# A change to a kernel

A Trainium2 kernel in raw Bass. Each change is traced through the code before it is run; then its result is given, and at the end why.

## The inputs

From the reference program:

~~~python
kernel_name = 'mk_dlrm_tower_d1_rec_r8_6b3d88'
~~~

The reference program's inputs, by name, type and shape:

~~~text
r_dense_features: float32 [512, 128]
ids: int32 [512, 26]
tbl_0: float32 [125000, 128]
tbl_1: float32 [1000, 128]
tbl_2: float32 [12500, 128]
tbl_3: float32 [1250, 128]
tbl_4: float32 [1250, 128]
tbl_5: float32 [1000, 128]
tbl_6: float32 [1000, 128]
tbl_7: float32 [1000, 128]
tbl_8: float32 [1250, 128]
tbl_9: float32 [1250, 128]
tbl_10: float32 [1250, 128]
tbl_11: float32 [1000, 128]
tbl_12: float32 [1000, 128]
tbl_13: float32 [12500, 128]
tbl_14: float32 [1000, 128]
tbl_15: float32 [1000, 128]
tbl_16: float32 [1250, 128]
tbl_17: float32 [1250, 128]
tbl_18: float32 [12500, 128]
tbl_19: float32 [12500, 128]
tbl_20: float32 [12500, 128]
tbl_21: float32 [12500, 128]
tbl_22: float32 [1000, 128]
tbl_23: float32 [1000, 128]
tbl_24: float32 [1000, 128]
tbl_25: float32 [1000, 128]
W_top1: float32 [479, 512]
b_top1: float32 [512]
W_top2: float32 [512, 256]
b_top2: float32 [256]
W_top3: float32 [256, 1]
~~~

## The kernel

This version passes the check below. Parts that the changes do not touch are left out, as marked.

~~~python
import concourse.bass as bass
from concourse import mybir
from contextlib import ExitStack
N_TABLES = 26
CHUNKS = 8
SELECTED = 12
def dlrm_tower_kernel(nc, ids, ids_rows, dense, sel_tables, tables, second, w1, w2, b2, w3, out):
    f32, f32r, i32 = mybir.dt.float32, mybir.dt.float32r, mybir.dt.int32
    ACT, ALU = mybir.ActivationFunctionType, mybir.AluOpType
    P = 128
    T = ids.shape[1]
    S = len(sel_tables)
    F = S + 1 + len(tables)
    M = len(tables)
    RP = sel_tables[0].shape[0] // CHUNKS
    R = F // 2
    Q = 4
    SLOT = 32
    SB = P // Q
    U = 4
    HB = SB // U
    NS = R + 1
    NK = -(-NS // Q)
    NG = -(-M // Q)
    H1, H2 = w1.shape[2], w2.shape[2]
    C1 = H1 // P
    HH, CH = H1 // 2, C1 // 2
    BP = T * P
    TB = 4
    BY_DMA = 3
    IB = 3
    HT = 4
    RB = 2
    GB = 3
    WS = 2
    WARM = 6
    WV = -(-(NK + 1) // WS)
    LEAD = RP - RP % 16
    table_parts = [slice(0, LEAD), slice(LEAD, RP)]
    HALF = CHUNKS * P // 2
    steps = [tuple(range(i, min(i + 2, S))) for i in range(0, S, 2)]
    NSTEP = len(steps)
    def step_of(i):
        return [n for n in range(NSTEP) if i in steps[n]][0]
    def group(q):
        return range(Q * q, min(Q * q + Q, M))
    def moved(t):
        return (t, "moved", None)
    groups = [(t, q) for t in (0, 1) for q in range(NG)]
    AFTER = [max(0, min(n - 1, NG)) for n in range(NSTEP + 1)]
    turns = groups + [moved(0)]
    for t in range(1, T - 1):
        turns += [(t + 1, 0), (t + 1, 1), (t - 1, None), (t + 1, 2), moved(t)] + [(t + 1, q) for q in range(3, NG)]
    turns += [(T - 2, None), moved(T - 1), (T - 1, 0, None), (T - 1, 1, None)]
    HN = BP // 2
    LAST = NSTEP - 1
    def turns_after(n):
        return turns[AFTER[n]:AFTER[n + 1]]
    BESIDE = turns.index(moved(0))
    bank_of = [4 + n % 2 if n < BESIDE else 3 + (n - BESIDE) % 3 for n in range(len(turns))]
    def user_before(n):
        return max([m for m in range(n) if bank_of[m] == bank_of[n]], default=None)
    def by_act(n):
        return n < AFTER[-1] or (turns[n][-1] is not None and turns[n][1] < 2)
    def act_turns(n):
        return len([m for m in range(n) if by_act(m)])
    def dve_turns(n):
        return n - act_turns(n)
    def loads(i):
        return sum(len(table_parts) if n < S else 1 for n in range(i % TB, i + 1, TB))
    def piece(i):
        return slice(WS * (i - S - 1), min(WS * (i - S), NK + 1))
    def by_dve(n, c):
        return (CHUNKS - 1) * n + c + 1
    def used(n, c):
        return CHUNKS * n + c + 1
    with ExitStack() as ctx:
        def sb(name, shape, dt=f32):
            return ctx.enter_context(nc.sbuf_tensor(name, shape, dt))
        def sem(name):
            return ctx.enter_context(nc.semaphore(name))
        ids_sb = sb("ids_sb", [P, T, M], i32)
        ids_short_rows = nc.dram_tensor("ids_short_rows", [S, BP], mybir.dt.int16).ap()
        ident = sb("ident", [P, P])
        ident_r = sb("ident_r", [S, S], f32r)
        rows = sb("rows", [P, RB, M, P])
# ... lines 87 to 102 left out
        picked = [sb(f"picked{i}", [P, NK, Q, SB]) for i in range(2)]
        sampled = [ids_bc[i][:, 0, :].rearrange("p (k n) -> p k n", k=NK) for i in range(2)]
        pairs_hi = [sb(f"pairs_hi{i}", [P, NK, P], f32r) for i in range(2)]
        ids_f = pairs_hi[0][0:S].rearrange("p k n -> p (k n)")
        pairs_lo = [sb(f"pairs_lo{i}", [P, NK, P], f32r) for i in range(2)]
        w1_room = onehots[:].rearrange("p c e n -> p (c e n)")
        def w1_piece(v, part):
            w = H1 * len(range(NK + 1)[piece(S + 1 + v)])
            return w1_room[:, 2 * WS * H1 * v + w * part:2 * WS * H1 * v + w * (part + 1)]
        def w1_at(part, k, cols=slice(0, H1)):
            return w1_piece(k // WS, part).rearrange("p (k n) -> p k n", n=H1)[:, k % WS, cols]
        w2_hi = sb("w2_hi", [P, C1, H2], f32r)
# ... lines 115 to 131 left out
        banks = ctx.enter_context(nc.psum_tensor("banks", [P, 8, H1], f32))
        l1_ps, l2_ps = banks[:, 6, :], banks[:, 7, :]
        l2_last = banks[:, 1, :]
        def bank(n, k):
            return banks[:, 2 * (n % 2) + k, :]
        def tr_ps(n):
            return banks[:, bank_of[n], :].rearrange("p (c n) -> p c n", n=P)
        def gram_ps(u):
            n = u % 2 if u < U else (u - U) % GB
            return banks[:, n, 0:HB * SLOT].rearrange("p (i g) -> p i g", g=SLOT)
        def user_of_gram_bank_before(u):
            return u - 2 if u < U + 2 else None if u == U + 2 else u - GB
        def l1_half(e):
            return l1_ps[:, 0:HH] if e == 0 else banks[:, 0, 0:HH]
        def tab_part(i, part):
            return (tab_lo if part else tab_hi)[i % HT][0:RP, :, :]
        def onehot(n, c):
            return onehots[0:RP, c, 0:len(steps[n]), :]
        def ids_of(n):
            return (ids_bc[n % 2] if n < BY_DMA else ids_bc_h[n % IB])[:, 0:len(steps[n]), :]
        def landed(n):
            return 16 * sum(len(steps[m]) for m in range(n, BY_DMA - 1, -IB))
# ... lines 154 to 182 left out
        zeroed = sem("zeroed")
        ident_ready = sem("ident_ready")
        pads_ready = sem("pads_ready")
        transposed = sem("transposed")
        turn_by_act = sem("turn_by_act")
        turn_by_dve = sem("turn_by_dve")
        dense_copied = sem("dense_copied")
        dense_hi_ready = sem("dense_hi_ready")
        dense_lo_ready = sem("dense_lo_ready")
        bias_hi_ready = sem("bias_hi_ready")
        bias_ready = sem("bias_ready")
        lower_ready = sem("lower_ready")
        ones_ready = sem("ones_ready")
        gram_done = sem("gram_done")
        second_ready = sem("second_ready")
        picked_by_act = sem("picked_by_act")
        picked_by_dve = sem("picked_by_dve")
        sampled_ready = sem("sampled_ready")
        pairs_hi_ready = sem("pairs_hi_ready")
        pairs_lo_ready = sem("pairs_lo_ready")
        layer1_done = sem("layer1_done")
        h1_ready = sem("h1_ready")
        layer2_done = sem("layer2_done")
        h1T_hi_ready = sem("h1T_hi_ready")
        sums_biased = sem("sums_biased")
        y_ready = sem("y_ready")
        y_turned = sem("y_turned")
        y_rows_ready = sem("y_rows_ready")
        stored = sem("stored")
        def turn_views(t, q):
            w = len(group(q))
            src = tr_ps(turns.index((t, q)))[:, 0:w, :].rearrange("p f n -> p n f")
            dst = feats[:, t, :, :, S + 1 + Q * q:S + 1 + Q * q + w].rearrange("p i s f -> p (i s) f")
            return src, dst
        def picked_views(t, h, which):
            src = gram_ps(U * t + h)[:, :, R * which:R * which + NS].rearrange("p i g -> p g i")
            dst = picked[t % 2][:, :, :, HB * h:HB * (h + 1)]
            return src, dst.rearrange("p k j i -> p (k j) i")[:, 0:NS, :]
        def moved_view(t):
            return tr_ps(turns.index(moved(t)))
        block = ctx.enter_context(nc.Block())
        @block.sync
        def _(sp):
            sp.dma_start(ids_i, ids_rows).then_inc(ids_rows_loaded, 16)
            for i in range(S + WV + 1):
                if i >= TB:
                    sp.wait_ge(lo_ready, i - TB + 1)
                if i < S:
                    src = sel_tables[i].rearrange("(p c) d -> p (c d)", c=CHUNKS)
                    if i == 0:
                        part = table_parts[0]
                        sp.dma_start(stage[0][part, 0:HALF], src[part, 0:HALF]).then_inc(half_loaded, 16)
                        sp.dma_start(stage[0][part, HALF:], src[part, HALF:]).then_inc(stage_loaded[0], 16)
                    else:
                        for part in table_parts:
                            sp.dma_start(stage[i % TB][part, :], src[part, :]).then_inc(stage_loaded[i % TB], 16)
                else:
                    src = w2 if i == S else w1[:, piece(i), :]
                    src = src.rearrange("p c n -> p (c n)")
                    sp.dma_start(stage[i % TB][:, 0:src.shape[1]], src).then_inc(stage_loaded[i % TB], 16)
                if i == 1:
                    sp.wait_ge(ids_short, 1)
# ... lines 245 to 257 left out
        def _(pool):
            nc.gpsimd.memset(ident[:], 0.0).then_inc(zeroed, 1)
            pool.wait_ge(zeroed, 1)
            nc.gpsimd.affine_select(out=ident[:], in_=ident[:], compare_op=ALU.not_equal, fill=1.0, base=0,
# ... lines 262 to 265 left out
            for t in range(T):
                for m in range(M):
                    if t >= RB and m % Q == 0:
                        pool.wait_ge(transposed, turns.index((t - RB, m // Q)) + 1)
                    nc.gpsimd.indirect_dma_start(
                        out=rows[:, t % RB, m, :], out_offset=None, in_=tables[m],
# ... lines 272 to 274 left out
        def _(pe):
            def warm_up(count):
                for _ in range(count):
                    nc.tensor.transpose(banks[:, 4, 0:P], ident[:], ident[:])
            def spread_ids(n):
                if n == 0:
                    pe.wait_ge(ids_float, 1)
                    pe.wait_ge(ident_r_ready, 1)
                else:
                    pe.wait_ge(ids_copied, n)
                if n == 1:
                    pe.wait_ge(second_ids_copied, 1)
                for k, i in enumerate(steps[n]):
                    last = nc.tensor.matmul(banks[:, 6 + k, :], ident_r[:, i:i + 1].to_broadcast([S, P]), ids_f,
                                            start=True, stop=True)
                last.then_inc(ids_spread, 1)
            def select_first():
                for k, part in ((0, 0), (0, 1), (1, 0), (1, 1)):
# ... lines 293 to 300 left out
                    for c in range(CHUNKS):
# ... lines 302 to 309 left out
                        if (k, part) == (1, 1):
                            last.then_inc(onehot_used, 1)
            def select_step(n):
                pe.wait_ge(hi_ready, steps[n][-1] + 1)
# ... lines 314 to 316 left out
                for c in range(CHUNKS):
# ... lines 318 to 321 left out
                    for k, i in enumerate(steps[n]):
                        for part in (0, 1):
                            last = nc.tensor.matmul(bank(n, k), tab_part(i, part)[:, c, :], onehots[0:RP, c, k, :],
                                                    start=(c == 0 and part == 0),
                                                    stop=(c == CHUNKS - 1 and part == 1))
                    last.then_inc(onehot_used, 1)
            def select_half(e, chunks=slice(0, CHUNKS)):
                n, cols = LAST, slice(HN * e, HN * (e + 1))
                if e == 0:
# ... lines 331 to 333 left out
                for c in range(CHUNKS)[chunks]:
# ... lines 335 to 340 left out
                    for k, i in enumerate(steps[n]):
                        for part in (0, 1):
                            last = nc.tensor.matmul(bank(n, k)[:, cols], tab_part(i, part)[:, c, :],
                                                    onehots[0:RP, c, k, cols], start=(c == 0 and part == 0),
                                                    stop=(c == CHUNKS - 1 and part == 1))
                    last.then_inc(onehot_used if e == 0 else second_used, 1)
            def free_turn(n):
                before = user_before(n)
                if before is None:
                    if bank_of[n] == 3:
                        pe.wait_ge(selected_copied, NSTEP + 1)
                elif by_act(before):
                    pe.wait_ge(turn_by_act, act_turns(before + 1))
                else:
                    pe.wait_ge(turn_by_dve, dve_turns(before + 1))
            def transpose_group(t, q):
                n = turns.index((t, q))
                pe.wait_ge(gathered[t][q], 16 * len(group(q)))
                free_turn(n)
                for c, m in enumerate(group(q)):
                    last = nc.tensor.transpose(tr_ps(n)[:, c, :], rows[:, t % RB, m, :], ident[:])
                last.then_inc(transposed, 1)
            def gram(t, h):
                u = U * t + h
# ... lines 365 to 367 left out
                if h == 0:
                    turned = [turns.index((t, q)) for q in range(NG)]
                    pe.wait_ge(turn_by_act, max(act_turns(n + 1) for n in turned if by_act(n)))
                    if t >= 1:
                        pe.wait_ge(turn_by_dve, max(dve_turns(n + 1) for n in turned if not by_act(n)))
                before = user_of_gram_bank_before(u)
                if before is None:
                    pe.wait_ge(selected_copied, NSTEP + 1)
                elif before >= 0:
                    pe.wait_ge(picked_by_dve, before + 1)
                for i in range(HB):
                    for s in range(Q):
                        x = feats[:, t, HB * h + i, s, 0:F]
                        last = nc.tensor.matmul(gram_ps(u)[SLOT * s:SLOT * s + F, i, 0:F], x, x, start=True, stop=True)
                last.then_inc(gram_done, 1)
            def move_picked(t):
                n = turns.index(moved(t))
                pe.wait_ge(sampled_ready, t + 1)
                free_turn(n)
                for k in range(NK):
                    last = nc.tensor.transpose(tr_ps(n)[:, k, :], sampled[t % 2][:, k, :], ident[:])
                last.then_inc(transposed, 1)
            def dense_products(t, acc, cols):
                nc.tensor.matmul(acc, dense_hi[:, t, :], w1_at(0, 0, cols), start=True, stop=False)
                nc.tensor.matmul(acc, dense_hi[:, t, :], w1_at(1, 0, cols), start=False, stop=False)
                nc.tensor.matmul(acc, dense_lo[:, t, :], w1_at(0, 0, cols), start=False, stop=False)
            def layer1_dense(t):
                if t == 0:
                    pe.wait_ge(ids_copied, BY_DMA)
                    pe.wait_ge(dense_lo_ready, 1)
                    pe.wait_ge(lo_ready, S + 2)
                else:
                    pe.wait_ge(h1_ready, t)
                dense_products(t, l1_ps, slice(0, H1))
            def layer1_hi(t, ks):
                pe.wait_ge(pairs_hi_ready, t + 1)
                for k in ks:
                    if t == 0:
                        pe.wait_ge(lo_ready, S + k // WS + 2)
                    x = pairs_hi[t % 2][:, k - 1, :]
                    nc.tensor.matmul(l1_ps, x, w1_at(0, k), start=False, stop=False)
                    nc.tensor.matmul(l1_ps, x, w1_at(1, k), start=False, stop=False)
            def layer1_lo(t):
                pe.wait_ge(turn_by_dve, dve_turns(turns.index(moved(t)) + 1))
                for k in range(1, NK + 1):
                    last = nc.tensor.matmul(l1_ps, pairs_lo[t % 2][:, k - 1, :], w1_at(0, k), start=False,
                                            stop=(k == NK))
                last.then_inc(layer1_done, 1)
            def transpose_hidden(t):
                n = turns.index((t, None))
                pe.wait_ge(h1_ready, t + 1)
                free_turn(n)
                for c in range(C1):
                    last = nc.tensor.transpose(tr_ps(n)[:, c, :], h1[t % 2][:, P * c:P * (c + 1)], ident[:])
                last.then_inc(transposed, 1)
            def layer2_start(t, acc):
                if t == 0:
                    pe.wait_ge(ids_copied, BY_DMA)
                    pe.wait_ge(lo_ready, S + 1)
                elif t < T - 1:
                    pe.wait_ge(sums_biased, t)
                else:
                    pe.wait_ge(bias_ready, 1)
                    pe.wait_ge(ones_ready, 1)
                    pe.wait_ge(picked_by_dve, U * t + 3)
                    nc.tensor.matmul(acc, ones[:], b2_rows[:], start=True, stop=False)
            def layer2_hi(t, acc, pieces=range(C1)):
                pe.wait_ge(h1T_hi_ready, t + (1 if pieces[0] == 0 else 2))
                for c in pieces:
                    nc.tensor.matmul(acc, h1T_hi[t % 2][:, c, :], w2_hi[:, c, :], start=(t < T - 1 and c == 0),
                                     stop=False)
                    nc.tensor.matmul(acc, h1T_hi[t % 2][:, c, :], w2_lo[:, c, :], start=False, stop=False)
            def layer2_lo(t, acc, pieces=range(C1)):
                n = turns.index((t, None) if t < T - 1 else (t, 0 if pieces[0] == 0 else 1, None))
                pe.wait_ge(turn_by_dve, dve_turns(n + 1))
                for c in pieces:
                    last = nc.tensor.matmul(acc, h1T_lo[t % 2][:, c, :], w2_hi[:, c, :], start=False,
                                            stop=(c == C1 - 1))
                if pieces[-1] == C1 - 1:
                    last.then_inc(layer2_done, 1)
            def layer2(t):
                layer2_start(t, l2_ps[:, 0:H2])
                layer2_hi(t, l2_ps[:, 0:H2])
                layer2_lo(t, l2_ps[:, 0:H2])
            def last_layer1_dense():
                pe.wait_ge(h1_ready, T - 1)
                dense_products(T - 1, l1_half(0), slice(0, HH))
                pe.wait_ge(picked_by_dve, U * (T - 1) + 2)
                dense_products(T - 1, l1_half(1), slice(HH, H1))
            def last_layer1_hi(e):
                pe.wait_ge(pairs_hi_ready, T)
                cols = slice(HH * e, HH * (e + 1))
                for k in range(1, NK + 1):
                    x = pairs_hi[(T - 1) % 2][:, k - 1, :]
                    nc.tensor.matmul(l1_half(e), x, w1_at(0, k, cols), start=False, stop=False)
                    nc.tensor.matmul(l1_half(e), x, w1_at(1, k, cols), start=False, stop=False)
            def last_layer1_lo(e):
                pe.wait_ge(turn_by_dve, dve_turns(turns.index(moved(T - 1)) + 1))
                cols = slice(HH * e, HH * (e + 1))
                for k in range(1, NK + 1):
                    last = nc.tensor.matmul(l1_half(e), pairs_lo[(T - 1) % 2][:, k - 1, :], w1_at(0, k, cols),
                                            start=False, stop=(k == NK))
                last.then_inc(layer1_done, 1)
            def last_transpose_hidden(e):
                n = turns.index((T - 1, e, None))
                pe.wait_ge(h1_ready, T + e)
                free_turn(n)
                for c in range(CH):
                    at = HH * e + P * c
                    last = nc.tensor.transpose(tr_ps(n)[:, c, :], h1[(T - 1) % 2][:, at:at + P], ident[:])
                last.then_inc(transposed, 1)
            pe.wait_ge(ident_ready, 1)
            warm_up(WARM)
            spread_ids(0)
            warm_up(WARM)
            for n in range(NSTEP):
# ... lines 484 to 494 left out
            transpose_group(1, 1)
            select_half(1, slice(0, 2))
            gram(0, 0)
            select_half(1, slice(2, 4))
            gram(0, 1)
            select_half(1, slice(4, 5))
            transpose_group(1, 2)
            gram(0, 2)
            select_half(1, slice(5, 6))
            transpose_group(1, 3)
            gram(0, 3)
            select_half(1, slice(6, CHUNKS))
            layer1_dense(0)
            for t in range(1, T):
                if t == 1:
                    move_picked(0)
                gram(t, 0)
                if t == 1:
                    transpose_group(2, 0)
                layer1_hi(t - 1, range(1, 3))
                gram(t, 1)
                layer1_hi(t - 1, range(3, NK + 1))
                gram(t, 2)
                layer1_lo(t - 1)
                gram(t, 3)
                if t == T - 1:
                    break
                if t >= 2:
                    transpose_group(t + 1, 0)
                transpose_group(t + 1, 1)
                transpose_hidden(t - 1)
                transpose_group(t + 1, 2)
                move_picked(t)
                layer1_dense(t)
                layer2_start(t - 1, l2_ps[:, 0:H2])
                layer2_hi(t - 1, l2_ps[:, 0:H2])
                for q in range(3, NG):
                    transpose_group(t + 1, q)
                layer2_lo(t - 1, l2_ps[:, 0:H2])
            transpose_hidden(T - 2)
            last_layer1_dense()
            layer2_start(T - 2, l2_ps[:, 0:H2])
            move_picked(T - 1)
            layer2_hi(T - 2, l2_ps[:, 0:H2])
            last_layer1_hi(0)
            last_layer1_lo(0)
            last_layer1_hi(1)
            last_transpose_hidden(0)
            last_layer1_lo(1)
            layer2_lo(T - 2, l2_ps[:, 0:H2])
            last_transpose_hidden(1)
            layer2_start(T - 1, l2_last[:, 0:H2])
            layer2_hi(T - 1, l2_last[:, 0:H2], range(0, CH))
            layer2_lo(T - 1, l2_last[:, 0:H2], range(0, CH))
            layer2_hi(T - 1, l2_last[:, 0:H2], range(CH, C1))
            layer2_lo(T - 1, l2_last[:, 0:H2], range(CH, C1))
            pe.wait_ge(y_ready, T)
            nc.tensor.matmul(l1_ps[0:T, 0:P], y[:], ident[:], start=True, stop=True).then_inc(y_turned, 1)
        @block.scalar
        def _(act):
            def copy_ids(n):
                act.wait_ge(ids_spread, n + 1)
                if n >= 2:
                    act.wait_ge(onehot_by_dve, by_dve(n - 2, CHUNKS - 2))
                    act.wait_ge(onehot_by_act, n - 1)
                w = 1 if n == 0 else len(steps[n])
                nc.scalar.activation(ids_of(n)[:, 0:w, :], banks[:, 6:6 + w, :], ACT.Copy).then_inc(ids_copied, 1)
            def load_ids(n):
                act.wait_ge(ids_kept, 16)
                if n >= BY_DMA + IB:
                    act.wait_ge(onehot_by_dve, by_dve(n - IB, CHUNKS - 2))
                    act.wait_ge(distance_ready, n - IB + 1)
                for k, i in enumerate(steps[n]):
                    act.dma_start(ids_bc_h[n % IB][:, k, :], ids_short_rows[i, :].partition_broadcast(P)).then_inc(
                        ids_landed[n % IB], 16)
            def make_hi(i):
                act.wait_ge(stage_loaded[i % TB], 16 * loads(i))
                if i == S:
                    nc.scalar.activation(w2_hi[:].rearrange("p c n -> p (c n)"), stage[i % TB][:],
                                         ACT.Copy).then_inc(hi_ready, 1)
                    return
                if i >= S:
                    act.wait_ge(second_used, min(WS * (i - S), NK + 1))
                    dst = w1_piece(i - S - 1, 0)
                    nc.scalar.activation(dst, stage[i % TB][:, 0:dst.shape[1]], ACT.Copy).then_inc(hi_ready, 1)
                    return
                if i >= HT:
                    act.wait_ge(onehot_used, used(step_of(i - HT), CHUNKS - 1))
                src = stage[i % TB][0:RP, :].rearrange("p (c d) -> p c d", d=P)
                first = CHUNKS // 2 if i == 0 else 0
                nc.scalar.activation(tab_part(i, 0)[:, first:, :], src[:, first:, :], ACT.Copy).then_inc(hi_ready, 1)
            def make_first_half_hi():
                act.wait_ge(half_loaded, 16 * len(table_parts))
                src = stage[0][0:RP, :].rearrange("p (c d) -> p c d", d=P)
                nc.scalar.activation(tab_part(0, 0)[:, 0:CHUNKS // 2, :], src[:, 0:CHUNKS // 2, :],
                                     ACT.Copy).then_inc(half_hi_ready, 1)
            def make_first_last_onehot(k):
                if k == 0:
                    act.wait_ge(row_numbers, 2)
                    act.wait_ge(ids_copied, 1)
                else:
                    act.wait_ge(second_ids_copied, 1)
                nc.scalar.activation(distance[0:RP, k, :], ids_bc[0][0:RP, k, :], ACT.Abs, scale=-1.0,
                                     bias=row_of[:, CHUNKS - 1:CHUNKS]).then_inc(
                    first_distance if k == 0 else distance_ready, 1)
                act.wait_ge(first_distance if k == 0 else distance_ready, 1)
                nc.scalar.activation(onehots[0:RP, CHUNKS - 1, k, :], distance[0:RP, k, :], ACT.Relu, scale=-1.0,
                                     bias=1.0).then_inc(first_by_act if k == 0 else onehot_by_act, 1)
            def make_distance(n):
                act.wait_ge(onehot_by_act, n)
                if n == 1:
                    act.wait_ge(first_by_act, 1)
                if n < BY_DMA:
                    act.wait_ge(ids_copied, n + 1)
                else:
                    act.wait_ge(ids_landed[n % IB], landed(n))
                nc.scalar.activation(distance[0:RP, 0:len(steps[n]), :], ids_of(n)[0:RP], ACT.Abs, scale=-1.0,
                                     bias=row_of[:, CHUNKS - 1:CHUNKS]).then_inc(distance_ready, 1)
            def make_last_onehot(n):
                act.wait_ge(distance_ready, n + 1)
                act.wait_ge(onehot_used, used(n - 1, CHUNKS - 1))
                nc.scalar.activation(onehot(n, CHUNKS - 1), distance[0:RP, 0:len(steps[n]), :], ACT.Relu, scale=-1.0,
                                     bias=1.0).then_inc(onehot_by_act, 1)
            def copy_selected(n, e=None):
                if e is None or e == 0:
                    act.wait_ge(onehot_used, used(n, CHUNKS - 1))
                else:
                    act.wait_ge(second_used, CHUNKS)
                w, first = len(steps[n]), steps[n][0]
                cols = slice(0, BP) if e is None else slice(HN * e, HN * (e + 1))
                src = banks[:, 2 * (n % 2):2 * (n % 2) + w, cols].rearrange("p f n -> p n f")
                dst = feats[:, :, :, :, first:first + w].rearrange("p t i s f -> p (t i s) f")[:, cols, :]
                nc.scalar.activation(dst, src, ACT.Copy).then_inc(selected_copied, 1)
            def hidden_hi(t, e=None):
                n = turns.index((t, None) if e is None else (t, e, None))
                pieces = slice(0, C1) if e is None else slice(CH * e, CH * (e + 1))
                act.wait_ge(transposed, n + 1)
                if t >= 2:
                    act.wait_ge(layer2_done, t - 1)
                dst = h1T_hi[t % 2][:, pieces, :]
                nc.scalar.activation(dst, tr_ps(n)[:, 0:dst.shape[1], :], ACT.Copy).then_inc(h1T_hi_ready, 1)
            def copy_turn(t, q):
                n = turns.index((t, q))
                if not by_act(n):
                    return
                act.wait_ge(transposed, n + 1)
                src, dst = turn_views(t, q)
                nc.scalar.activation(dst, src, ACT.Copy).then_inc(turn_by_act, 1)
            def copy_picked(t, h):
                act.wait_ge(gram_done, U * t + h + 1)
                if t >= 2:
                    act.wait_ge(sampled_ready, t - 1)
                src, dst = picked_views(t, h, 0)
                nc.scalar.activation(dst, src, ACT.Copy).then_inc(picked_by_act, 1)
            def split_hi(t):
                act.wait_ge(transposed, turns.index(moved(t)) + 1)
                if t >= 2:
                    act.wait_ge(layer1_done, t - 1)
                nc.scalar.activation(pairs_hi[t % 2][:], moved_view(t), ACT.Copy).then_inc(pairs_hi_ready, 1)
            def copy_dense():
                act.wait_ge(dense_loaded, 16)
                nc.scalar.activation(feats[:, :, :, :, S].rearrange("p t i s -> p (t i s)"),
                                     dense_sb[:].rearrange("p t n -> p (t n)"), ACT.Copy).then_inc(dense_copied, 1)
                nc.scalar.activation(dense_hi[:].rearrange("d t (s i) -> d t s i", s=Q),
                                     dense_sb[:].rearrange("d t (i s) -> d t s i", s=Q), ACT.Copy).then_inc(
                    dense_hi_ready, 1)
            def prepare_bias():
                act.wait_ge(small_loaded, 48)
                nc.scalar.activation(b2_hi[:], b2_sb[:], ACT.Copy).then_inc(bias_hi_ready, 1)
                nc.scalar.activation(ones[:], ident[0:2, :], ACT.Relu, scale=0.0, bias=1.0).then_inc(ones_ready, 1)
            def relu1(t):
                act.wait_ge(layer1_done, t + 1)
                if t >= 2:
                    act.wait_ge(transposed, turns.index((t - 2, None)) + 1)
                nc.scalar.activation(h1[t % 2], l1_ps, ACT.Relu).then_inc(h1_ready, 1)
            def last_relu1(e):
                act.wait_ge(layer1_done, T + e)
                if e == 0:
                    act.wait_ge(transposed, turns.index((T - 3, None)) + 1)
                nc.scalar.activation(h1[(T - 1) % 2][:, HH * e:HH * (e + 1)], l1_half(e), ACT.Relu).then_inc(
                    h1_ready, 1)
# ... lines 676 to 717 left out
            make_hi(S + 2)
            split_hi(0)
            copy_turn(2, 0)
            make_hi(S + WV)
            prepare_bias()
            for t in range(1, T):
                copy_picked(t, 0)
                copy_picked(t, 1)
                copy_picked(t, 2)
                relu1(t - 1)
                copy_picked(t, 3)
                if t == T - 1:
                    break
                if t >= 2:
                    copy_turn(t + 1, 0)
                copy_turn(t + 1, 1)
                hidden_hi(t - 1)
                split_hi(t)
            hidden_hi(T - 2)
            split_hi(T - 1)
            last_relu1(0)
            hidden_hi(T - 1, 0)
            last_relu1(1)
            hidden_hi(T - 1, 1)
        @block.vector
        def _(dve):
            def make_lo(i):
                dve.wait_ge(hi_ready, i + 1)
                if i == S:
                    nc.vector.tensor_tensor(w2_lo[:].rearrange("p c n -> p (c n)"), stage[i % TB][:],
                                            w2_hi[:].rearrange("p c n -> p (c n)").bitcast(f32),
                                            ALU.subtract).then_inc(lo_ready, 1)
                    return
                if i >= S:
                    hi, lo = w1_piece(i - S - 1, 0), w1_piece(i - S - 1, 1)
                    nc.vector.tensor_tensor(lo, stage[i % TB][:, 0:hi.shape[1]], hi.bitcast(f32),
                                            ALU.subtract).then_inc(lo_ready, 1)
                    return
                if i >= HT:
                    dve.wait_ge(onehot_used, used(step_of(i - HT), CHUNKS - 1))
                src = stage[i % TB][0:RP, :].rearrange("p (c d) -> p c d", d=P)
                nc.vector.tensor_tensor(tab_part(i, 1), src, tab_part(i, 0).bitcast(f32), ALU.subtract).then_inc(
                    lo_ready, 1)
            def make_onehots(n):
                if n < BY_DMA:
                    dve.wait_ge(ids_copied, n + 1)
                else:
                    dve.wait_ge(ids_landed[n % IB], landed(n))
                for c in range(CHUNKS - 1):
                    dve.wait_ge(onehot_used, used(n - 1, c))
                    nc.vector.tensor_scalar(onehot(n, c), ids_of(n)[0:RP], row_of[:, c:c + 1], None,
                                            ALU.is_equal).then_inc(onehot_by_dve, 1)
            def make_first_onehots(k):
                if k == 0:
                    dve.wait_ge(row_numbers, 2)
                    dve.wait_ge(ids_copied, 1)
                else:
                    dve.wait_ge(second_ids_copied, 1)
                for c in range(CHUNKS - 1):
                    nc.vector.tensor_scalar(onehots[0:RP, c, k, :], ids_bc[0][0:RP, k, :], row_of[:, c:c + 1], None,
                                            ALU.is_equal).then_inc(first_by_dve if k == 0 else onehot_by_dve, 1)
            def copy_turn(t, q):
                n = turns.index((t, q))
                if by_act(n):
                    return
                dve.wait_ge(transposed, n + 1)
                src, dst = turn_views(t, q)
                nc.vector.tensor_copy(dst, src).then_inc(turn_by_dve, 1)
            def copy_picked(t, h):
                if t + h == 0:
                    dve.wait_ge(second_ready, 1)
                dve.wait_ge(picked_by_act, U * t + h + 1)
                src, dst = picked_views(t, h, 1)
                at = second_of[:].rearrange("p k j -> p (k j)")[:, 0:NS]
                nc.vector.copy_predicated(dst, at.unsqueeze(2).to_broadcast(list(src.shape)), src).then_inc(
                    picked_by_dve, 1)
            def order_by_sample(t):
                if t == 0:
                    dve.wait_ge(pads_ready, 1)
                    dve.wait_ge(onehot_used, used(BY_DMA - 1, CHUNKS - 1))
                if t >= 2:
                    dve.wait_ge(transposed, turns.index(moved(t - 2)) + 1)
                dve.wait_ge(picked_by_dve, U * (t + 1))
                nc.vector.transpose(sampled[t % 2].rearrange("p k n -> p (k n)"),
                                    picked[t % 2][:].rearrange("p k j i -> p (k j i)")).then_inc(sampled_ready, 1)
            def split_lo(t):
                dve.wait_ge(pairs_hi_ready, t + 1)
                if t >= 2:
                    dve.wait_ge(layer1_done, t - 1)
                nc.vector.tensor_tensor(pairs_lo[t % 2][:], moved_view(t), pairs_hi[t % 2][:].bitcast(f32),
                                        ALU.subtract).then_inc(turn_by_dve, 1)
            def hidden_lo(t, e=None):
                n = turns.index((t, None) if e is None else (t, e, None))
                pieces = slice(0, C1) if e is None else slice(CH * e, CH * (e + 1))
                dve.wait_ge(h1T_hi_ready, t + 1 + (e or 0))
                if t >= 2:
                    dve.wait_ge(layer2_done, t - 1)
                dst, hi = h1T_lo[t % 2][:, pieces, :], h1T_hi[t % 2][:, pieces, :]
                nc.vector.tensor_tensor(dst, tr_ps(n)[:, 0:dst.shape[1], :], hi.bitcast(f32),
                                        ALU.subtract).then_inc(turn_by_dve, 1)
            def finish(t):
                if t == 0:
                    dve.wait_ge(small_loaded, 48)
                else:
                    dve.wait_ge(y_ready, t)
                dve.wait_ge(layer2_done, t + 1)
                acc = l2_last[:, 0:H2]
                if t < T - 1:
                    nc.vector.tensor_tensor(biased, l2_ps[:, 0:H2], b2_bc, ALU.add).then_inc(sums_biased, 1)
                    dve.wait_ge(sums_biased, t + 1)
                    acc = biased
                nc.vector.scalar_tensor_tensor(h2w3, acc, 0.0, w3_bc[:], ALU.max, ALU.mult,
                                               accum_out=y[:, t:t + 1]).then_inc(y_ready, 1)
            dve.wait_ge(row_numbers, 1)
            nc.vector.tensor_copy(row_of[:], row_of_i[:]).then_inc(row_numbers, 1)
            dve.wait_ge(ident_ready, 1)
            nc.vector.tensor_copy(ident_r[:], ident[0:S, 0:S]).then_inc(ident_r_ready, 1)
            nc.vector.tensor_scalar(minus_lower[:], ident[0:2, 1:2], -1.0, None, ALU.mult).then_inc(lower_ready, 1)
            dve.wait_ge(ids_rows_loaded, 16)
            nc.vector.tensor_copy(ids_f, ids_i).then_inc(ids_float, 1)
            nc.vector.tensor_copy(ids_h, ids_i).then_inc(ids_short, 1)
            dve.wait_ge(ids_spread, 1)
            nc.vector.tensor_copy(ids_bc[0][:, 1, :], banks[:, 7, :]).then_inc(second_ids_copied, 1)
            make_first_onehots(0)
            make_lo(0)
# ... lines 843 to 851 left out
            for i in range(2):
                last = nc.vector.memset(picked[i][:, NK - 1, 2:Q, :], 1.0)
            last.then_inc(pads_ready, 1)
            dve.wait_ge(second_loaded, 16)
            nc.vector.tensor_copy(second_of[:], second_sb[:].rearrange("p j k -> p k j")).then_inc(second_ready, 1)
            dve.wait_ge(dense_hi_ready, 1)
            nc.vector.tensor_tensor(dense_lo[:].rearrange("d t (s i) -> d t s i", s=Q),
                                    dense_sb[:].rearrange("d t (i s) -> d t s i", s=Q),
                                    dense_hi[:].bitcast(f32).rearrange("d t (s i) -> d t s i", s=Q),
                                    ALU.subtract).then_inc(dense_lo_ready, 1)
            make_lo(S)
            copy_picked(0, 0)
# ... lines 864 to 866 left out
            copy_picked(0, 2)
            copy_turn(1, 3)
            copy_picked(0, 3)
            order_by_sample(0)
            make_lo(S + 2)
            split_lo(0)
            make_lo(S + WV)
            dve.wait_ge(bias_hi_ready, 1)
            dve.wait_ge(lower_ready, 1)
            nc.vector.scalar_tensor_tensor(b2_rows[:], b2_hi[:].bitcast(f32), minus_lower[:, 0:1], b2_sb[:], ALU.mult,
                                           ALU.add).then_inc(bias_ready, 1)
            for t in range(1, T):
                copy_picked(t, 0)
                if t >= 2:
                    finish(t - 2)
                copy_picked(t, 1)
                copy_picked(t, 2)
                copy_picked(t, 3)
                order_by_sample(t)
                if t == T - 1:
                    break
                hidden_lo(t - 1)
                copy_turn(t + 1, 2)
                split_lo(t)
                copy_turn(t + 1, 3)
            hidden_lo(T - 2)
            split_lo(T - 1)
            hidden_lo(T - 1, 0)
            finish(T - 2)
            hidden_lo(T - 1, 1)
            finish(T - 1)
            dve.wait_ge(y_turned, 1)
            nc.vector.tensor_copy(y_rows.rearrange("t (i s) -> t s i", s=Q),
                                  l1_ps[0:T, 0:P].rearrange("t (s i) -> t s i", s=Q)).then_inc(y_rows_ready, 1)
def kernel(**inputs):
    import numpy as np
    import concourse.bacc as bacc
    from concourse import mybir
    from concourse.bass_utils import run_bass_kernel_spmd as run
    P, F, Q = 128, N_TABLES + 1, 4
    nc = bacc.Bacc("TRN2", target_bir_lowering=False, num_devices=1)
    arrays = {}
    def give(name, a):
        a = np.ascontiguousarray(a)
        arrays[f"in_{name}"] = a
        return nc.dram_tensor(f"in_{name}", a.shape, mybir.dt.from_np(a.dtype), kind="ExternalInput").ap()
    ids = np.asarray(inputs["ids"])
    B = ids.shape[0]
# ... lines 915 to 924 left out
    R = F // 2
    NK = -(-(R + 1) // Q)
    w1 = np.zeros((P, NK + 1, W1.shape[1]), W1.dtype)
    second = np.zeros((Q, 32, Q, NK), np.int32)
    row = {pair: n for n, pair in enumerate((f, g) for f in range(F) for g in range(f + 1, F))}
# ... lines 930 to 946 left out
    out = nc.dram_tensor("out_0", (B, 1), mybir.dt.float32, kind="ExternalOutput").ap()
# ... lines 948 to 952 left out
~~~

## The check

Each version is built for the chip and then run in the instruction-level simulator with its race detector on. The run must end, and the outputs must be finite and agree with the reference within bounds. A version can fail by a data race, a semaphore race, a deadlock, NaN or inf, wrong values, a read of memory that it has not written, or a refusal by the build. The simulator fills memory that was never written with NaN and refuses most reads of bytes that still belong to an earlier tile.

## Change 1, to the kernel above

~~~diff
--- before.py
+++ after.py
@@ -54,6 +54,7 @@
     turns += [(T - 2, None), moved(T - 1), (T - 1, 0, None), (T - 1, 1, None)]
     HN = BP // 2
     LAST = NSTEP - 1
+    HK = NK // 2
     def turns_after(n):
         return turns[AFTER[n]:AFTER[n + 1]]
     BESIDE = turns.index(moved(0))
@@ -198,6 +199,9 @@
         picked_by_act = sem("picked_by_act")
         picked_by_dve = sem("picked_by_dve")
         sampled_ready = sem("sampled_ready")
+        half_sampled = sem("half_sampled")
+        half_moved = sem("half_moved")
+        half_pairs_hi_ready = sem("half_pairs_hi_ready")
         pairs_hi_ready = sem("pairs_hi_ready")
         pairs_lo_ready = sem("pairs_lo_ready")
         layer1_done = sem("layer1_done")
@@ -387,6 +391,16 @@
                 for k in range(NK):
                     last = nc.tensor.transpose(tr_ps(n)[:, k, :], sampled[t % 2][:, k, :], ident[:])
                 last.then_inc(transposed, 1)
+            def move_last(half):
+                n = turns.index(moved(T - 1))
+                if half == 0:
+                    pe.wait_ge(half_sampled, 1)
+                    free_turn(n)
+                else:
+                    pe.wait_ge(sampled_ready, T)
+                for k in range(NK)[HK * half:HK * half + HK]:
+                    last = nc.tensor.transpose(tr_ps(n)[:, k, :], sampled[(T - 1) % 2][:, k, :], ident[:])
+                last.then_inc(half_moved if half == 0 else transposed, 1)
             def dense_products(t, acc, cols):
                 nc.tensor.matmul(acc, dense_hi[:, t, :], w1_at(0, 0, cols), start=True, stop=False)
                 nc.tensor.matmul(acc, dense_hi[:, t, :], w1_at(1, 0, cols), start=False, stop=False)
@@ -432,7 +446,7 @@
                     pe.wait_ge(picked_by_dve, U * t + 3)
                     nc.tensor.matmul(acc, ones[:], b2_rows[:], start=True, stop=False)
             def layer2_hi(t, acc, pieces=range(C1)):
-                pe.wait_ge(h1T_hi_ready, t + (1 if pieces[0] == 0 else 2))
+                pe.wait_ge(h1T_hi_ready, t + (2 if t == T - 1 and pieces[0] > 0 else 1))
                 for c in pieces:
                     nc.tensor.matmul(acc, h1T_hi[t % 2][:, c, :], w2_hi[:, c, :], start=(t < T - 1 and c == 0),
                                      stop=False)
@@ -455,9 +469,12 @@
                 pe.wait_ge(picked_by_dve, U * (T - 1) + 2)
                 dense_products(T - 1, l1_half(1), slice(HH, H1))
             def last_layer1_hi(e):
-                pe.wait_ge(pairs_hi_ready, T)
                 cols = slice(HH * e, HH * (e + 1))
                 for k in range(1, NK + 1):
+                    if k <= HK:
+                        pe.wait_ge(half_pairs_hi_ready, 1)
+                    else:
+                        pe.wait_ge(pairs_hi_ready, T)
                     x = pairs_hi[(T - 1) % 2][:, k - 1, :]
                     nc.tensor.matmul(l1_half(e), x, w1_at(0, k, cols), start=False, stop=False)
                     nc.tensor.matmul(l1_half(e), x, w1_at(1, k, cols), start=False, stop=False)
@@ -534,9 +551,11 @@
             transpose_hidden(T - 2)
             last_layer1_dense()
             layer2_start(T - 2, l2_ps[:, 0:H2])
-            move_picked(T - 1)
-            layer2_hi(T - 2, l2_ps[:, 0:H2])
+            move_last(0)
+            layer2_hi(T - 2, l2_ps[:, 0:H2], range(0, CH))
+            move_last(1)
             last_layer1_hi(0)
+            layer2_hi(T - 2, l2_ps[:, 0:H2], range(CH, C1))
             last_layer1_lo(0)
             last_layer1_hi(1)
             last_transpose_hidden(0)
@@ -651,6 +670,15 @@
                 if t >= 2:
                     act.wait_ge(layer1_done, t - 1)
                 nc.scalar.activation(pairs_hi[t % 2][:], moved_view(t), ACT.Copy).then_inc(pairs_hi_ready, 1)
+            def split_last_hi(half):
+                if half == 0:
+                    act.wait_ge(half_moved, 1)
+                    act.wait_ge(layer1_done, T - 2)
+                else:
+                    act.wait_ge(transposed, turns.index(moved(T - 1)) + 1)
+                ks = slice(HK * half, HK * half + HK)
+                nc.scalar.activation(pairs_hi[(T - 1) % 2][:, ks, :], moved_view(T - 1)[:, ks, :], ACT.Copy).then_inc(
+                    half_pairs_hi_ready if half == 0 else pairs_hi_ready, 1)
             def copy_dense():
                 act.wait_ge(dense_loaded, 16)
                 nc.scalar.activation(feats[:, :, :, :, S].rearrange("p t i s -> p (t i s)"),
@@ -734,7 +762,8 @@
                 hidden_hi(t - 1)
                 split_hi(t)
             hidden_hi(T - 2)
-            split_hi(T - 1)
+            split_last_hi(0)
+            split_last_hi(1)
             last_relu1(0)
             hidden_hi(T - 1, 0)
             last_relu1(1)
@@ -800,6 +829,13 @@
                 dve.wait_ge(picked_by_dve, U * (t + 1))
                 nc.vector.transpose(sampled[t % 2].rearrange("p k n -> p (k n)"),
                                     picked[t % 2][:].rearrange("p k j i -> p (k j i)")).then_inc(sampled_ready, 1)
+            def order_last_by_sample():
+                dve.wait_ge(transposed, turns.index(moved(T - 3)) + 1)
+                dve.wait_ge(picked_by_dve, U * T)
+                src = picked[(T - 1) % 2][:].rearrange("p k j i -> p k (j i)")
+                for ks, ready in ((slice(0, HK), half_sampled), (slice(HK, NK), sampled_ready)):
+                    nc.vector.transpose(sampled[(T - 1) % 2][:, ks, :].rearrange("p k n -> p (k n)"),
+                                        src[:, ks, :].rearrange("p k n -> p (k n)")).then_inc(ready, 1)
             def split_lo(t):
                 dve.wait_ge(pairs_hi_ready, t + 1)
                 if t >= 2:
@@ -882,13 +918,14 @@
                 copy_picked(t, 1)
                 copy_picked(t, 2)
                 copy_picked(t, 3)
-                order_by_sample(t)
                 if t == T - 1:
                     break
+                order_by_sample(t)
                 hidden_lo(t - 1)
                 copy_turn(t + 1, 2)
                 split_lo(t)
                 copy_turn(t + 1, 3)
+            order_last_by_sample()
             hidden_lo(T - 2)
             split_lo(T - 1)
             hidden_lo(T - 1, 0)
~~~

### Trace

1. The diff, hunk by hunk.
 - `HK = NK // 2`.
 - Three new semaphores: `half_sampled`, `half_moved`, `half_pairs_hi_ready`.
 - `move_last(half)` on PE: reads `sampled[(T-1)%2]`, writes `tr_ps(turns.index(moved(T-1)))` in two halves.
 - `layer2_hi`: the threshold on `h1T_hi_ready`.
 - `last_layer1_hi`: waits per k.
 - PE order: `move_last(0)`, half of `layer2_hi(T-2)`, `move_last(1)`, `last_layer1_hi(0)`, the other half.
 - `split_last_hi(half)` on ACT: reads the same PSUM bank, writes `pairs_hi`; two calls replace `split_hi(T-1)`.
 - `order_last_by_sample` on DVE: two transposes from `picked` to `sampled`; the loop skips the old call at `t == T-1`.

2. Numbers. `F` is 27 in the host code and `SELECTED = 12`; with S = 12, M = 14, R = 13, NS = 14, NK = 4, NG = 4, HK = 2. `sampled` reshapes a row of BP into NK runs that feed 128-wide transposes, so BP = 512 and T = 4. `turns` has `moved(0)` at 8, `moved(1)` at 13, `moved(2)` at 19, `(2, None)` at 21, `moved(3)` at 22, then 23 and 24. BESIDE = 8, so turn 22 has bank 3 + 14 % 3 = 5, turn 19 bank 3 + 11 % 3 = 5, turn 21 bank 4, turn 23 bank 3.

3. Does the split DVE transpose yield the same bytes? The engine transposes 32×32 blocks. The old call covered 512 columns; the new ones cover columns 0 to 255 and 256 to 511. The cut falls on a block boundary, and source and destination use the same k slices, so every block lands as before. `dve.wait_ge(picked_by_dve, U * T)` is 16, every predicated copy. The reuse wait names `moved(1)`, which is what `t - 2` gave at t = 3. Closed.

4. Do the counts on `sampled_ready` still work? t = 0, 1, 2 give 3, and the second half gives 4 = T. `move_last(1)` waits for 4. `copy_picked` on ACT waits for at most t - 1 = 2. `half_sampled` is written once and awaited at 1. Closed.

5. Is bank 5 free before `move_last(0)`? `free_turn(22)` finds user 19. `by_act(19)` is false since `moved(2)` ends in None and 19 is not below AFTER[-1] = 4. PE therefore waits on `turn_by_dve` through `split_lo(2)`, which itself came after ACT's `split_hi(2)`. The previous readers are finished. Closed.

6. Can the new waits form a cycle? DVE's `order_last_by_sample` needs only picked copies and an old PE turn. PE's `move_last(0)` follows it; ACT's `split_last_hi(0)` needs `half_moved` and `layer1_done` 2. PE's first `layer2_hi` half needs `h1T_hi_ready` 3, given by `hidden_hi(2)`, queued on ACT ahead of `split_last_hi(0)`. `move_last(1)` needs DVE only; `split_last_hi(1)` then has `transposed` 23. `last_layer1_hi(0)` receives `half_pairs_hi_ready` 1 for k = 1, 2 and `pairs_hi_ready` 4 for k = 3, 4. No cycle.

7. Is `layer2_hi` right when split at t = 2? The threshold is 3 for both pieces; without the edit the second piece would have asked for 4, which ACT gives only after later PE work. `start` is set only at c = 0. The interposed `last_layer1_hi(0)` writes bank 6, not bank 7, so the accumulation in `l2_ps` is undisturbed. At t = 3 the pieces ask for 4 and 5, as before. Closed.

8. Are the halves of `pairs_hi[1]` complete before use? ACT writes k slots 0 and 1, then 2 and 3. PE uses slot `k - 1`, so k ≤ 2 matches the first half. `split_lo(3)` waits for `pairs_hi_ready` 4, after both ACT writes. `layer1_done` T - 2 = 2 covers the previous PE readers of that buffer, as the old t - 1 did; only the first half states it, but PE's own order and the same ACT queue carry it to the second. Closed.

9. Who touches bank 5 between the two halves? PE's first half ends with `last.then_inc(half_moved if half == 0 else transposed, 1)`. ACT then runs `nc.scalar.activation(pairs_hi[(T - 1) % 2][:, ks, :], moved_view(T - 1)[:, ks, :], ACT.Copy)` with ks = 0:2, a read of columns 0 to 255 of bank 5 on all 128 partitions. PE's second half writes columns 256 to 511 of bank 5 on the same 128 partitions. The bytes are disjoint; the bank and all four quadrants are shared. The Trainium skill's PSUM page states that a TensorE write and a ScalarE read in one bank and quadrant collide even at disjoint columns, with a hardware error and wrong reads, and that the guard must be by bank rather than by address.

10. Does any wait put that ACT read before the second PE write? PE between the halves runs `layer2_hi(2, ..., range(0, CH))`, whose wait is `h1T_hi_ready` 3: ACT signalled it in `hidden_hi(2)`, ahead of `split_last_hi(0)`, so it says nothing of the read. `move_last(1)` waits only on `sampled_ready` 4, from a DVE transpose that waits for no ACT split. It skips `free_turn`. The first wait on `half_pairs_hi_ready` is in `last_layer1_hi(0)`, after `move_last(1)` in PE's order. Nothing orders the pair.

11. Could time alone keep them apart? The four layer-2 matmuls between may or may not outlast a 256-column ACT copy; issue time is no ordering. The pair stays open whatever the durations. By contrast, the printed tail gives its halves separate banks: `l1_half` uses banks 6 and 0, the hidden halves banks 3 and 4. So the other concurrent halves of the tail do not share this exposure.

12. Remaining neighbours. `split_last_hi(1)` waits for `transposed` 23 and cannot meet the second PE write. `split_lo(3)` reads the whole of bank 5 after both ACT reads. The transposes in this bank accumulate nothing, so bit clearing in the bank harms no partial sum.

13. Weighing: data flow, counts and progress hold, and no operand looks illegal. The one fault is the unordered pair on bank 5, ACT's first-half read against PE's `move_last(1)`. The forecast is a race report for a PSUM bank conflict. The remaining doubt is whether the detector counts disjoint columns in one bank, or only accesses that overlap in simulated time.

Verdict before the run: it fails with a data race (chance of passing: 24 in 100).

### Result

The version failed with a data race.

~~~text
PsumBankConflict: PSUM bank conflict (core 0): Activation READ(banks) and the earlier PE WRITE(banks) both use PSUM bank 5, partitions 0-31, and nothing orders them: the earlier instruction is PE instruction #917 and engine Activation is only synchronized with PE instructions through #911.
Prior Instruction I-1394 :  PE Matmult out=[dt.float32@banks_set+2944:[[4096, 128], [1, 128]]] in=[dt.float32@ident_set:[[128, 128], [1, 128]], dt.float32@ids_bc1_set+384:[[1024, 128], [1, 128]]] start_tensor_calc=True stop_tensor_calc=True is_transpose=True tile_size=(128, 128) tile_position=(0, 0)  update:S[transposed]++1
Current Instruction I-1679 : ACT Activation wait:S[layer1_done]>=2 out=[dt.float32r@pairs_hi1_set:[[512, 128], [1, 256]]] in=[dt.float32@banks_set+2560:[[4096, 128], [1, 256]], 0, 1, 0] func=ActivationFunctionType.Copy  update:S[half_pairs_hi_ready]++1
~~~

## Trying a fix

Steps 9 and 10 found this. I-1394, PE #917, is the last transpose of `move_last(1)`; I-1679 is `split_last_hi(0)`, synchronized with PE only through #911. The repair must make the second half await `half_pairs_hi_ready`; a separate bank would also require changing the whole-bank `moved_view`.

~~~diff
--- before.py
+++ after.py
@@ -399,4 +399,5 @@
                 else:
                     pe.wait_ge(sampled_ready, T)
+                    pe.wait_ge(half_pairs_hi_ready, 1)
                 for k in range(NK)[HK * half:HK * half + HK]:
                     last = nc.tensor.transpose(tr_ps(n)[:, k, :], sampled[(T - 1) % 2][:, k, :], ident[:])
~~~

The wait puts ACT's first read of bank 5 before PE's second write. It cannot close a cycle: `split_last_hi(0)` needs `half_moved` 1 and `layer1_done` 2, and `hidden_hi(2)` ahead of it needs `transposed` 22, all signalled by earlier PE work. No count changes. The remaining risk is a later fault that the first report hid; the neighbouring banks and the split thresholds check out, so a pass is likely. Chance of passing: 91 in 100.

The patched version passed the check.

The pass confirms that the added wait clears the reported conflict; the patched version was not run on a chip. The patch cures the fault. It gives up only the overlap of ACT's first-half read with PE's second-half transposes. "must" is too strong: the second half could go to another bank. For that, either `moved_view` or its readers, among them `split_lo`, would need changing.

## Why change 1 failed

The rule comes from the Trainium skill's PSUM page: two engines on one bank and quadrant need an order, even at disjoint columns. The original kernel's `move_picked` writes all four transposes before its one `transposed` increment, for which `split_hi` waits. If the accesses overlapped on a chip, the result would be a `PSUM_COLLISION` error and, mostly, wrong read data, by that page; the version was not run on one.

The trace in hindsight. Steps 9 and 10 decided it, and both hold. The result settles the doubt left in step 13: the checker counts disjoint columns of one bank, and its complaint is that "nothing orders them". The patched version passed with that order supplied and both halves still in the one bank.

To carry over. When a PSUM turn is split so that another engine starts on the first half early, check that the second half's TensorE write is in another bank, in other quadrants of the bank, or ordered with that engine's read; disjoint columns of one bank and quadrant are not enough.
